# A change to a kernel

A Trainium2 kernel in Tile for eight cores. Each change is traced through the code before it is run; then its result is given, and at the end why.

## The inputs

From the reference program:

~~~python
kernel_name = 'mk_flamingo_gated_d1_seqx_r4_d4fdd2'
~~~

The reference program's inputs, by name, type and shape, before any split over the cores:

~~~text
x: bfloat16 [1, 2048, 256]
ctx_1024: bfloat16 [1, 1601, 256]
g_xattn: bfloat16 [1]
g_ffn: bfloat16 [1]
L0_ffn_gate_w: bfloat16 [256, 8]
L0_ffn_gate_b: bfloat16 [8]
L0_ffn_expert_w: bfloat16 [8, 256, 512]
L0_ffn_expert_b: bfloat16 [8, 512]
L0_ffn_out_w: bfloat16 [512, 256]
L0_ffn_out_b: bfloat16 [256]
~~~

## The kernel

This version passes the check below.

~~~python
import contextlib
from concourse import bass, mybir
from concourse.libnrt import PhysicalAddress
from concourse.replica_groups import get_dma_mask_from_physical, logical_to_physical_core_id
F32 = mybir.dt.float32
F16 = mybir.dt.float16
BF16 = mybir.dt.bfloat16
U32 = mybir.dt.uint32
ACTF = mybir.ActivationFunctionType
ALU = mybir.AluOpType
AX = mybir.AxisListType
ENG = mybir.EngineType
J = 13
LAST = 1601 - 12 * 128
CH = [(0, 5), (5, 9), (9, 13)]
PAIRS = [(0,), (1, 2), (3, 4), (5, 6), (7, 8), (9, 10), (11, 12)]
EPS = 1e-5
FIRST = [4, 1]
def input_shard_spec():
    ax = ("core_a", "core_b", "hbm")
    return {
        "x": (None, ax, None),
        "L0_ffn_expert_w": (ax, None, None),
    }
def kernel(tc, ins, outs):
    nc = tc.nc
    x, ctx = ins["x"], ins["ctx_1024"]
    out = outs[0]
    es = contextlib.ExitStack()
    with es:
        sb = es.enter_context(tc.sbuf_pool(name="sb", bufs=1))
        ps = es.enter_context(tc.psum_pool(name="ps", bufs=1))
        V, G, A_, P, SP = nc.vector, nc.gpsimd, nc.scalar, nc.tensor, nc.sync
        def S(shape, dt, name):
            return sb.tile(shape, dt, name=name)
        def PT(shape, dt):
            return ps.tile(shape, dt, name="pt", tag="t", bufs=2)
        def PS():
            return ps.tile([128, 2, 256], F32, name="pc", tag="s", bufs=3)
        def PW():
            return ps.tile([128, 2, 256], F32, name="pw", tag="w", bufs=1)
        xs = S([128, 2, 272], BF16, "xs")
        E = S([128, J, 272], BF16, "E")
        ew = S([128, 2, 512], BF16, "ew")
        ow = S([128, 4, 256], BF16, "ow")
        gw = S([128, 2, 8], BF16, "gw")
        gbb = S([128, 8], BF16, "gbb")
        eb = S([8, 512], BF16, "eb")
        ob = S([8, 256], BF16, "ob")
        gx = S([128, 1], BF16, "gx")
        gf = S([128, 1], BF16, "gf")
        ET = S([128, J, 2, 128], BF16, "ET")
        Wall = [S([128, 8, 256], BF16, "Wall%d" % c) for c in range(2)]
        Wme = [S([128, 256], BF16, "Wme%d" % c) for c in range(2)]
        stat = [S([128, 2, b - a], F32, "stat%d" % k) for k, (a, b) in enumerate(CH[:2])]
        stats = [S([128, 8, 2, b - a], F32, "stats%d" % k) for k, (a, b) in enumerate(CH[:2])]
        nl = CH[2][1] - CH[2][0]
        m2 = S([128, nl], F32, "m2")
        m2s = S([128, 8, nl], F32, "m2s")
        s2 = S([128, nl], F32, "s2")
        s2s = S([128, 8, nl], F32, "s2s")
        mine = [(stat[0][:, 0, :], stat[0][:, 1, :]), (stat[1][:, 0, :], stat[1][:, 1, :]), (m2[:], s2[:])]
        alls = [(stats[0][:, :, 0, :], stats[0][:, :, 1, :]), (stats[1][:, :, 0, :], stats[1][:, :, 1, :]), (m2s[:], s2s[:])]
        yme = S([128, 2, 256], BF16, "yme")
        yall = [S([128, 8, 256], BF16, "yall%d" % i) for i in range(2)]
        es.enter_context(tc.manual_schedule(engines={ENG.PE, ENG.Activation, ENG.DVE, ENG.Pool}))
        V.memset(E[64:128, 12, 0:256], 0.0)
        SP.dma_start(out=xs[:, :, 0:256], in_=x[0, :, :].rearrange("(p i) d -> p i d", i=2))
        for a, b in ((0, 4), (4, 8), (8, 12)):
            SP.dma_start(out=E[:, a:b, 0:256], in_=ctx[0, a * 128:b * 128, :].rearrange("(j p) d -> p j d", p=128))
        SP.dma_start(out=gf[:], in_=ins["g_ffn"][:].unsqueeze(0).to_broadcast([128, 1]))
        SP.dma_start(out=gx[:], in_=ins["g_xattn"][:].unsqueeze(0).to_broadcast([128, 1]))
        SP.dma_start(out=E[0:LAST, 12, 0:256], in_=ctx[0, 1536:1601, :])
        SP.dma_start(out=gw[:], in_=ins["L0_ffn_gate_w"][:, :].rearrange("(c p) e -> p c e", p=128))
        SP.dma_start(out=ew[:], in_=ins["L0_ffn_expert_w"][0, :, :].rearrange("(c p) h -> p c h", p=128))
        SP.dma_start(out=ow[:], in_=ins["L0_ffn_out_w"][:, :].rearrange("(c p) o -> p c o", p=128))
        SP.dma_start(out=eb[:], in_=ins["L0_ffn_expert_b"][:, :])
        SP.dma_start(out=ob[:], in_=ins["L0_ffn_out_b"][:].unsqueeze(0).to_broadcast([8, 256]))
        SP.dma_start(out=gbb[:], in_=ins["L0_ffn_gate_b"][:].unsqueeze(0).to_broadcast([128, 8]))
        with tc.collective(replica_groups=[list(range(8))],
                           shared_outs=[Wall[0][:], Wall[1][:], stats[0][:], stats[1][:], m2s[:], s2s[:], yall[0][:], yall[1][:]], sems=7) as cc:
            semW, semS0, semS1, semM2, semS2, semY0, semY1 = cc.sems
            px = [ps.tile([128, 512], F32, name="px0", tag="c0", bufs=1)]
            wz = S([128, 512], BF16, "wz")
            V.memset(wz[:], 0.0)
            def warm2(n):
                for _ in range(n):
                    P.matmul(scratch[:].rearrange("p a b -> p (a b)"), wz[:, 0:128], wz[:], start=True, stop=True)
            def warm(n, i=0):
                for _ in range(n):
                    P.matmul(px[i][:], wz[:, 0:128], wz[:], start=True, stop=True)
            mhalf = S([128, 2], F32, "mhalf")
            V.memset(mhalf[:], -0.5)
            tl = S([128, 1], F32, "tl")
            A_.activation(tl[:], mhalf[:, 0:1], ACTF.Exp)
            idb = S([128, 128], BF16, "idb")
            idh = S([128, 128], F16, "idh")
            G.memset(idb[:], 1.0)
            G.affine_select(out=idb[:], in_=idb[:], compare_op=ALU.is_equal, fill=0.0, base=0,
                            pattern=[[-1, 128]], channel_multiplier=1)
            M = S([128, 2, 256], BF16, "M")
            V.memset(M[:], -1.0 / 256.0)
            V.tensor_copy(idh[:], idb[:])
            for c in range(2):
                V.tensor_scalar(M[:, c, c * 128:(c + 1) * 128], idb[:], -1.0 / 256.0, None, ALU.add)
            warm(6)
            st1 = S([128, 2, 6], F32, "st1")
            mv1 = S([128, 2, 2], F32, "mv1")
            ve1 = S([128, 2], F32, "ve1")
            rs1 = S([128, 2], F32, "rs1")
            sd1 = S([128, 2], F32, "sd1")
            xn = S([128, 2, 256], F16, "xn")
            xnT = S([128, 2, 256], F16, "xnT")
            for i in range(2):
                V.bn_stats(st1[:, i, :], xs[:, i, 0:256])
            for i in range(2):
                V.bn_aggr(mv1[:, i, :], st1[:, i, :])
                V.tensor_scalar(ve1[:, i:i + 1], mv1[:, i, 1:2], EPS, None, ALU.add)
                G.tensor_tensor(rs1[:, i:i + 1], ve1[:, i:i + 1], mhalf[:, 0:1], ALU.pow)
            G.tensor_tensor(sd1[:], ve1[:], rs1[:], ALU.mult)
            iop = S([128, 1], F32, "iop")
            G.iota(iop[:], [[1, 1]], base=0, channel_multiplier=1, allow_small_or_imprecise_dtypes=True)
            iok = S([128, 1024], F16, "iok")
            G.iota(iok[:], [[1, 1024]], base=0, channel_multiplier=0, allow_small_or_imprecise_dtypes=True)
            Bp = S([128, 256], F16, "Bp")
            G.memset(Bp[:], 0.0)
            ioe = S([128, 128], F32, "ioe")
            G.iota(ioe[:], [[1, 128]], base=0, channel_multiplier=128, allow_small_or_imprecise_dtypes=True)
            def et(b, eng, tag="t"):
                js = PAIRS[b]
                pt = ps.tile([128, 2, 2, 128], BF16, name={"t": "pt", "s": "pc", "w": "pw"}[tag], tag=tag, bufs={"t": 2, "s": 3, "w": 1}[tag])
                for q, j in enumerate(js):
                    for c in range(2):
                        P.transpose(pt[:, q, c, :], E[:, j, c * 128:(c + 1) * 128], idb[:])
                n = len(js)
                (V.tensor_copy if eng == "v" else A_.copy)(ET[:, js[0]:js[0] + n, :, :], pt[:, 0:n])
            A = S([128, J, 256], F16, "A")
            maxes = {}
            def score(b, between=None):
                js = PAIRS[b]
                n = len(js)
                pc = PS()
                for q, j in enumerate(js):
                    for c in range(2):
                        P.matmul(pc[:, q, :], ET[:, j, c, :], xnT[:, c, :], start=(c == 0), stop=(c == 1))
                j = js[0]
                k = [k for k, (ja, jb) in enumerate(CH) if ja <= j < jb][0]
                o = j - CH[k][0]
                m, ss = mine[k]
                V.tensor_reduce(m[:, o:o + n], pc[:, 0:n, :], AX.X, ALU.max, negate=True)
                for q, j in enumerate(js):
                    A_.activation(A[:, j, :], pc[:, q, :], ACTF.Exp, bias=m[:, o + q:o + q + 1], accum_out=ss[:, o + q:o + q + 1])
                    if between is not None and q == 0:
                        between()
            def share(dst, src, sem, pat):
                inc = cc.remote_dma_broadcast_einops(dst, src, remote_sem=sem, repeat=pat)
                cc.wait_inc(sem, inc, acquire=[dst])
            tgx = S([128, 1], F32, "tgx")
            tgf = S([128, 1], F32, "tgf")
            ptx = [PT([128, 2, 128], F16), ps.tile([128, 2, 128], F16, name="px1", tag="c1", bufs=1)]
            def x_n(i):
                V.tensor_scalar(xn[:, i, :], xs[:, i, 0:256], mv1[:, i, 0:1], rs1[:, i:i + 1], ALU.subtract, ALU.mult)
            def x_T(i):
                for c in range(2):
                    P.transpose(ptx[i][:, c, :], xn[:, i, c * 128:(c + 1) * 128], idh[:])
                V.tensor_copy(xnT[:, :, i * 128:(i + 1) * 128], ptx[i][:])
            et(0, "a", "s")
            et(1, "a", "s")
            x_n(0)
            x_n(1)
            et(2, "a", "s")
            x_T(0)
            et(3, "a")
            x_T(1)
            px.append(ps.tile([128, 512], F32, name="px1", tag="c1", bufs=1))
            et(5, "v", "w")
            et(4, "a")
            A_.activation(tgf[:], gf[:], ACTF.Tanh)
            A_.activation(tgx[:], gx[:], ACTF.Tanh)
            score(0)
            score(1)
            et(6, "v")
            score(2)
            obg = S([8, 256], F32, "obg")
            G.tensor_scalar(obg[:], ob[:], tgf[0:8, :], None, ALU.mult)
            share(stats[0][:], stat[0][:], semS0, "R p k j -> S p R k j")
            score(3)
            pgc = PW()
            for c in range(2):
                for k in range(2):
                    P.matmul(pgc[:, 0, c * 8:(c + 1) * 8], M[:, k, c * 128:(c + 1) * 128], gw[:, k, :], start=(k == 0), stop=(k == 1))
            for h in range(4):
                P.matmul(pgc[:, 0, 16 + h * 8:24 + h * 8], eb[:, h * 128:(h + 1) * 128], idb[0:8, 0:8], start=True, stop=True)
            gwc = S([128, 2, 8], F16, "gwc")
            V.tensor_copy(gwc[:].rearrange("p c e -> p (c e)"), pgc[:, 0, 0:16])
            ebT = S([128, 4, 8], BF16, "ebT")
            V.tensor_copy(ebT[:].rearrange("p h e -> p (h e)"), pgc[:, 0, 16:48])
            score(4)
            share(stats[1][:], stat[1][:], semS1, "R p k j -> S p R k j")
            ewT = S([128, 2, 4, 128], F16, "ewT")
            pt2 = [ps.tile([128, 4, 128], F32, name="pt", tag="t", bufs=2) for _ in range(2)]
            def ew_T(c):
                for h in range(4):
                    for k in range(2):
                        P.matmul(pt2[c][:, h, :], ew[:, k, h * 128:(h + 1) * 128], M[:, k, c * 128:(c + 1) * 128], start=(k == 0), stop=(k == 1))
            def wprime(c):
                pw = PS()
                for h in range(4):
                    P.matmul(pw[:, 0, :], ewT[:, c, h, :], ow[:, h, :], start=(h == 0), stop=(h == 3))
                return pw
            wincs = []
            def wsend(c, pw):
                A_.activation(Wme[c][:], pw[:, 0, :], ACTF.Copy, scale=tgf[:])
                wincs.append(cc.remote_dma_broadcast_einops(Wall[c][:], Wme[c][:], remote_sem=semW, repeat="R p o -> S p R o"))
                if c == 1:
                    cc.wait_inc(semW, sum(wincs), acquire=[Wall[0][:], Wall[1][:]])
            ew_T(0)
            V.tensor_copy(ewT[:, 0], pt2[0][:])
            pg = PW()
            pgv = pg[:].rearrange("p a b -> p (a b)")[:, 0:15 * 8].rearrange("p (j e) -> p j e", e=8)
            A2 = S([128, J, 256], F16, "A2")
            wide = [jb - ja for ja, jb in CH]
            gm = [S([128, n], F32, "gm%d" % k) for k, n in enumerate(wide)]
            df = [S([128, 9, n], F32, "df%d" % k) for k, n in enumerate(wide)]
            ex = [S([128, 9, n], F32, "ex%d" % k) for k, n in enumerate(wide)]
            pr = [S([128, 8, n], F32, "pr%d" % k) for k, n in enumerate(wide)]
            Z = [S([128, n], F32, "Z%d" % k) for k, n in enumerate(wide)]
            rz = [S([128, n], F32, "rz%d" % k) for k, n in enumerate(wide)]
            sc = [S([128, n], F32, "sc%d" % k) for k, n in enumerate(wide)]
            def gmax(k):
                V.tensor_reduce(gm[k][:], alls[k][0].rearrange("p r j -> p j r"), AX.X, ALU.min)
            def diff(k):
                V.tensor_tensor(df[k][:, 0:8, :], gm[k][:].unsqueeze(1).to_broadcast([128, 8, wide[k]]), alls[k][0], ALU.subtract)
                V.tensor_tensor(df[k][:, 8, :], gm[k][:], mine[k][0], ALU.subtract)
            def expo(k):
                A_.activation(ex[k][:], df[k][:], ACTF.Exp)
            def prod(k):
                V.tensor_tensor(pr[k][:], ex[k][:, 0:8, :], alls[k][1], ALU.mult)
            def zsum(k):
                V.tensor_reduce(Z[k][:], pr[k][:].rearrange("p r j -> p j r"), AX.X, ALU.add)
            def recip(k):
                V.reciprocal(rz[k][:], Z[k][:])
            def scale(k):
                V.scalar_tensor_tensor(sc[k][:], rz[k][:], tgx[:], ex[k][:, 8, :], ALU.mult, ALU.mult)
            def a2(j, eng="v"):
                k = [k for k, (ja, jb) in enumerate(CH) if ja <= j < jb][0]
                f = sc[k][:, j - CH[k][0]:j - CH[k][0] + 1]
                if eng == "g":
                    G.tensor_scalar(A2[:, j, :], A[:, j, :], f, None, ALU.mult)
                elif eng == "a":
                    A_.activation(A2[:, j, :], A[:, j, :], ACTF.Copy, scale=f)
                else:
                    V.tensor_scalar(A2[:, j, :], A[:, j, :], f, None, ALU.mult)
            def att(j, i):
                P.matmul(px[i][:, 0:272], A2[:, j, i * 128:(i + 1) * 128], E[:, j, :], start=False, stop=(j == J - 1))
            def early():
                gmax(0)
                diff(0)
                expo(0)
            score(5, early)
            score(6)
            share(m2s[:], m2[:], semM2, "R p j -> S p R j")
            for j in range(J):
                for c in range(2):
                    P.matmul(pgv[:, j, :], ET[:, j, c, :], gwc[:, c, :], start=(c == 0), stop=(c == 1))
            for i in range(2):
                for c in range(2):
                    P.matmul(pgv[:, J + i, :], xnT[:, c, i * 128:(i + 1) * 128], gwc[:, c, :], start=(c == 0), stop=(c == 1))
            pw0 = wprime(0)
            ew_T(1)
            pb = PS()
            for h in range(4):
                P.matmul(pb[0:8, 0, :], ebT[:, h, :], ow[:, h, :], start=(h == 0), stop=(h == 3))
            xg = S([128, 2, 8], F32, "xg")
            prod(0)
            V.tensor_tensor(xg[:], pgv[:, J:J + 2, :], sd1[:].unsqueeze(2).to_broadcast([128, 2, 8]), ALU.mult)
            zsum(0)
            V.tensor_copy(E[:, :, 256:264], pgv[:, 0:J, :])
            G.tensor_copy(xs[:, :, 256:264], xg[:])
            G.tensor_tensor(xs[:, :, 264:272], xg[:], xs[:, :, 256:264], ALU.subtract)
            recip(0)
            V.tensor_tensor(E[:, :, 264:272], pgv[:, 0:J, :], E[:, :, 256:264], ALU.subtract)
            scale(0)
            for i in range(2):
                P.matmul(px[i][:, 0:272], idb[:], xs[:, i, :], start=True, stop=False)
            share(s2s[:], s2[:], semS2, "R p j -> S p R j")
            A_.copy(ewT[:, 1], pt2[1][:])
            gmax(1)
            a2(0)
            a2(3, "g")
            wsend(0, pw0)
            att(0, 0)
            att(0, 1)
            diff(1)
            expo(1)
            pw1 = wprime(1)
            a2(1)
            a2(2)
            a2(4, "a")
            wsend(1, pw1)
            for j in (1, 2):
                att(j, 0)
                att(j, 1)
            for j in (4, 3):
                att(j, 0)
                att(j, 1)
            prod(1)
            gmax(2)
            zsum(1)
            diff(2)
            expo(2)
            recip(1)
            scale(1)
            prod(2)
            a2(5)
            a2(7, "g")
            a2(8, "a")
            zsum(2)
            a2(6)
            recip(2)
            scale(2)
            for j in (5, 6, 8):
                att(j, 0)
                att(j, 1)
            att(7, 0)
            a2(9)
            a2(11, "a")
            a2(10)
            a2(12)
            V.scalar_tensor_tensor(Bp[0:8, :], pb[0:8, 0, :], tgf[0:8, :], obg[:], ALU.mult, ALU.add)
            nf = 9
            for j in (9, 10, 11, 12):
                att(j, 0)
            def T(shape, dt, name):
                return [S(shape, dt, name + str(i)) for i in range(2)]
            xh, xT = T([128, 256], F16, "xh"), T([128, 2, 128], F16, "xT")
            Ys = T([128, 8, 256], F16, "Ys")
            st, mv = S([128, 2, 6], F32, "st2"), S([128, 2, 2], F32, "mv2")
            ve, rs = S([128, 2], F32, "ve2"), S([128, 2], F32, "rs2")
            lsum, lg, mx = T([128, 8], F32, "lsum"), T([128, 8], F32, "lg"), T([128, 8], F32, "mx")
            ix, key, keyh = S([128, 2, 8], U32, "ix"), S([128, 2], F32, "key"), S([128, 2], F16, "keyh")
            dg, mkT = T([128, 8, 128], F16, "dg"), S([128, 2, 128], F16, "mkT")
            keyb = S([128, 128], F16, "keyb")
            mask = S([128, 8, 128], F16, "mask")
            xm = S([128, 2, 8, 128], F16, "xm")
            def to_h(i):
                if i == 0:
                    A_.copy(xh[i][:], px[i][:, 0:256])
                else:
                    A_.activation(xh[i][:], px[i][:, 0:256], ACTF.Copy, scale=rs[:, i:i + 1])
            def to_T(i):
                pt = PT([128, 2, 128], F16)
                for c in range(2):
                    P.transpose(pt[:, c, :], xh[i][:, c * 128:(c + 1) * 128], idh[:])
                A_.copy(xT[i][:], pt[:])
            def multiply(i, q, tag="s"):
                py = {"s": PS, "w": PW, "t": lambda: ps.tile([128, 2, 256], F32, name="pt", tag="t", bufs=2)}[tag]()
                for c in range(2):
                    P.matmul(py[:], xT[i][:, c, :], Wall[c][:, 2 * q:2 * q + 2, :], start=(c == 0), stop=(c == 1))
                return py
            def expert(i, q, tag="s"):
                py = multiply(i, q, tag)
                A_.copy(Ys[i][:, 2 * q:2 * q + 2, :], py[:])
            def pick(i, e, stop=False):
                P.matmul(px[i][:, 0:256], dg[i][:, e, :], Ys[i][:, e, :], start=False, stop=stop, skip_group_check=True)
            def bias(i, stop=False):
                P.matmul(px[i][:, 0:256], mkT[:, i, :], Bp[:], start=False, stop=stop, skip_group_check=True)
            def masks(a, b):
                V.tensor_tensor(mask[:, a:b, :], iok[:, a * 128:b * 128].rearrange("p (e t) -> p e t", t=128),
                                keyb[:].unsqueeze(1).to_broadcast([128, b - a, 128]), ALU.is_equal)
            def masked_x(a, b):
                V.tensor_tensor(xm[:, :, a:b, :], mask[:, a:b, :].unsqueeze(1).to_broadcast([128, 2, b - a, 128]),
                                xT[1][:].unsqueeze(2).to_broadcast([128, 2, b - a, 128]), ALU.mult)
            def masked_expert(e, stop=False):
                for c in range(2):
                    P.matmul(px[1][:, 0:256], xm[:, c, e, :], Wall[c][:, e, :], start=False, stop=(stop and c == 1), skip_group_check=True)
            def finish(i):
                A_.copy(yme[:, i, :], px[i][:, 0:256])
            to_h(0)
            V.bn_stats(st[:, 0, :], px[0][:, 0:256])
            for j in (7, 9, 10, 11, 12):
                att(j, 1)
            to_T(0)
            V.bn_stats(st[:, 1, :], px[1][:, 0:256])
            for i in range(2):
                V.bn_aggr(mv[:, i, :], st[:, i, :])
            V.tensor_scalar(ve[:], mv[:, :, 1], EPS, None, ALU.add)
            G.tensor_tensor(rs[:], ve[:], mhalf[:], ALU.pow)
            for i in range(2):
                V.tensor_reduce(lsum[i][:], px[i][:, 256:272].rearrange("p (h e) -> p e h", h=2), AX.X, ALU.add)
            expert(0, 0)
            to_h(1)
            expert(0, 1)
            for i in range(2):
                V.scalar_tensor_tensor(lg[i][:], lsum[i][:], rs[:, i:i + 1], gbb[:], ALU.mult, ALU.add)
            for i in range(2):
                V.max(mx[i][:], lg[i][:])
            for i in range(2):
                V.max_index(ix[:, i, :], mx[i][:], lg[i][:])
            V.tensor_scalar(key[:], ix[:, :, 0], 128.0, iop[:], ALU.mult, ALU.add)
            V.tensor_scalar(keyh[:], ix[:, :, 0], 128.0, iop[:], ALU.mult, ALU.add)
            V.tensor_scalar(dg[0][:].rearrange("p e t -> p (e t)"), iok[:], key[:, 0:1], rs[:, 0:1], ALU.is_equal, ALU.mult)
            py = multiply(0, 2)
            to_T(1)
            A_.copy(Ys[0][:, 4:6, :], py[:])
            expert(0, 3, "w")
            pk = ps.tile([128, 2, 128], F32, name="pt", tag="t", bufs=2)
            for i in (1, 0):
                P.matmul(pk[:, i, :], keyh[:, i:i + 1].to_broadcast([128, 128]), idh[:], start=True, stop=True)
            expert(1, 0, "t")
            V.tensor_copy(keyb[:], pk[:, 1, :])
            n = 2 * FIRST[1]
            V.tensor_scalar(dg[1][:, 0:n, :].rearrange("p e t -> p (e t)"), iok[:, 0:n * 128], key[:, 1:2], None, ALU.is_equal)
            masks(2, 4)
            masked_x(2, 4)
            V.tensor_tensor(mkT[:], pk[:], ioe[:].unsqueeze(1).to_broadcast([128, 2, 128]), ALU.is_equal)
            masks(4, 8)
            masked_x(4, 6)
            masked_x(6, 8)
            for e in range(6):
                pick(0, e)
            bias(0)
            pick(0, 6)
            pick(0, 7, True)
            finish(0)
            for e in range(2, 4):
                masked_expert(e)
            pick(1, 0)
            pick(1, 1)
            bias(1)
            for e in range(4, 8):
                masked_expert(e, e == 7)
            finish(1)
            ov = out[0, :, :].rearrange("(r p i) d -> p r i d", p=128, i=2)
            for arm in tc.SwitchCoreId([ENG.Pool, ENG.SP], n=128):
                rank = arm.logical % 8
                base = arm.logical - rank
                root = logical_to_physical_core_id(base)
                pa0 = PhysicalAddress.from_phys(root)
                if rank != 0:
                    mask = get_dma_mask_from_physical(int(arm) % 128, root)
                    for i, sm in enumerate((semY0, semY1)):
                        cc.remote_dma(yall[i][:, rank], yme[:, i], remote_sem=sm, pid=pa0.pnc, routing_id=pa0.rid, dma_engine_mask=mask)
                else:
                    n = sum(bin(get_dma_mask_from_physical(logical_to_physical_core_id(base + r), root)).count("1")
                            for r in range(1, 8))
                    cc.wait_inc(semY0, n, acquire=[yall[0][:]])
                    cc.wait_inc(semY1, n, acquire=[yall[1][:]])
                    for i in range(2):
                        nc.sync.dma_start(out=ov[:, 0, i], in_=yme[:, i])
                        nc.sync.dma_start(out=ov[:, 1:8, i], in_=yall[i][:, 1:8])
~~~

## The check

Each version is built for the chip and then run in the instruction-level simulator with its race detector on. The run must end, and the outputs must be finite and agree with the reference within bounds. A version can fail by a data race, a semaphore race, a deadlock, NaN or inf, wrong values, a read of memory that it has not written, or a refusal by the build. The simulator fills memory that was never written with NaN and refuses most reads of bytes that still belong to an earlier tile. Tile gives a tile its slot at its first write; tiles of one tag take their slots in the order in which the code first writes them, while other ready work may be reordered; a deadlock over slots is found when the kernel is built.

## Change 1, to the kernel above

~~~diff
--- before.py
+++ after.py
@@ -115,8 +115,8 @@
                 V.bn_stats(st1[:, i, :], xs[:, i, 0:256])
             for i in range(2):
                 V.bn_aggr(mv1[:, i, :], st1[:, i, :])
-                V.tensor_scalar(ve1[:, i:i + 1], mv1[:, i, 1:2], EPS, None, ALU.add)
-                G.tensor_tensor(rs1[:, i:i + 1], ve1[:, i:i + 1], mhalf[:, 0:1], ALU.pow)
+                G.tensor_scalar(rs1[:, i:i + 1], mv1[:, i, 1:2], EPS, -0.5, ALU.add, ALU.pow)
+            V.tensor_scalar(ve1[:], mv1[:, :, 1], EPS, None, ALU.add)
             G.tensor_tensor(sd1[:], ve1[:], rs1[:], ALU.mult)
             iop = S([128, 1], F32, "iop")
             G.iota(iop[:], [[1, 1]], base=0, channel_multiplier=1, allow_small_or_imprecise_dtypes=True)
@@ -175,9 +175,9 @@
             px.append(ps.tile([128, 512], F32, name="px1", tag="c1", bufs=1))
             et(5, "v", "w")
             et(4, "a")
+            score(0)
             A_.activation(tgf[:], gf[:], ACTF.Tanh)
             A_.activation(tgx[:], gx[:], ACTF.Tanh)
-            score(0)
             score(1)
             et(6, "v")
             score(2)
@@ -185,6 +185,12 @@
             G.tensor_scalar(obg[:], ob[:], tgf[0:8, :], None, ALU.mult)
             share(stats[0][:], stat[0][:], semS0, "R p k j -> S p R k j")
             score(3)
+            ewT = S([128, 2, 4, 128], F16, "ewT")
+            pt2 = [ps.tile([128, 4, 128], F32, name="pt", tag="t", bufs=2) for _ in range(2)]
+            def ew_T(c):
+                for h in range(4):
+                    for k in range(2):
+                        P.matmul(pt2[c][:, h, :], ew[:, k, h * 128:(h + 1) * 128], M[:, k, c * 128:(c + 1) * 128], start=(k == 0), stop=(k == 1))
             pgc = PW()
             for c in range(2):
                 for k in range(2):
@@ -195,14 +201,9 @@
             V.tensor_copy(gwc[:].rearrange("p c e -> p (c e)"), pgc[:, 0, 0:16])
             ebT = S([128, 4, 8], BF16, "ebT")
             V.tensor_copy(ebT[:].rearrange("p h e -> p (h e)"), pgc[:, 0, 16:48])
+            ew_T(0)
             score(4)
             share(stats[1][:], stat[1][:], semS1, "R p k j -> S p R k j")
-            ewT = S([128, 2, 4, 128], F16, "ewT")
-            pt2 = [ps.tile([128, 4, 128], F32, name="pt", tag="t", bufs=2) for _ in range(2)]
-            def ew_T(c):
-                for h in range(4):
-                    for k in range(2):
-                        P.matmul(pt2[c][:, h, :], ew[:, k, h * 128:(h + 1) * 128], M[:, k, c * 128:(c + 1) * 128], start=(k == 0), stop=(k == 1))
             def wprime(c):
                 pw = PS()
                 for h in range(4):
@@ -214,7 +215,6 @@
                 wincs.append(cc.remote_dma_broadcast_einops(Wall[c][:], Wme[c][:], remote_sem=semW, repeat="R p o -> S p R o"))
                 if c == 1:
                     cc.wait_inc(semW, sum(wincs), acquire=[Wall[0][:], Wall[1][:]])
-            ew_T(0)
             V.tensor_copy(ewT[:, 0], pt2[0][:])
             pg = PW()
             pgv = pg[:].rearrange("p a b -> p (a b)")[:, 0:15 * 8].rearrange("p (j e) -> p j e", e=8)
@@ -336,7 +336,7 @@
             xh, xT = T([128, 256], F16, "xh"), T([128, 2, 128], F16, "xT")
             Ys = T([128, 8, 256], F16, "Ys")
             st, mv = S([128, 2, 6], F32, "st2"), S([128, 2, 2], F32, "mv2")
-            ve, rs = S([128, 2], F32, "ve2"), S([128, 2], F32, "rs2")
+            rs = S([128, 2], F32, "rs2")
             lsum, lg, mx = T([128, 8], F32, "lsum"), T([128, 8], F32, "lg"), T([128, 8], F32, "mx")
             ix, key, keyh = S([128, 2, 8], U32, "ix"), S([128, 2], F32, "key"), S([128, 2], F16, "keyh")
             dg, mkT = T([128, 8, 128], F16, "dg"), S([128, 2, 128], F16, "mkT")
@@ -384,8 +384,7 @@
             V.bn_stats(st[:, 1, :], px[1][:, 0:256])
             for i in range(2):
                 V.bn_aggr(mv[:, i, :], st[:, i, :])
-            V.tensor_scalar(ve[:], mv[:, :, 1], EPS, None, ALU.add)
-            G.tensor_tensor(rs[:], ve[:], mhalf[:], ALU.pow)
+            G.tensor_scalar(rs[:], mv[:, :, 1], EPS, -0.5, ALU.add, ALU.pow)
             for i in range(2):
                 V.tensor_reduce(lsum[i][:], px[i][:, 256:272].rearrange("p (h e) -> p e h", h=2), AX.X, ALU.add)
             expert(0, 0)
@@ -410,18 +409,17 @@
             expert(1, 0, "t")
             V.tensor_copy(keyb[:], pk[:, 1, :])
             n = 2 * FIRST[1]
+            V.tensor_tensor(mkT[:, 0, :], pk[:, 0, :], ioe[:], ALU.is_equal)
+            masks(2, 4)
             V.tensor_scalar(dg[1][:, 0:n, :].rearrange("p e t -> p (e t)"), iok[:, 0:n * 128], key[:, 1:2], None, ALU.is_equal)
-            masks(2, 4)
             masked_x(2, 4)
-            V.tensor_tensor(mkT[:], pk[:], ioe[:].unsqueeze(1).to_broadcast([128, 2, 128]), ALU.is_equal)
             masks(4, 8)
+            V.tensor_tensor(mkT[:, 1, :], pk[:, 1, :], ioe[:], ALU.is_equal)
             masked_x(4, 6)
             masked_x(6, 8)
-            for e in range(6):
+            for e in range(8):
                 pick(0, e)
-            bias(0)
-            pick(0, 6)
-            pick(0, 7, True)
+            bias(0, True)
             finish(0)
             for e in range(2, 4):
                 masked_expert(e)
~~~

### Trace

**Step 1. The hunks.**
- Hunk 1: `ve1` and the DVE-then-Pool `rs1` chain become one Pool `tensor_scalar` (add, pow) per `i`. `ve1` is filled afterwards by one DVE op over [128, 2]. Buffers: `mv1`, `rs1`, `ve1`, `sd1`.
- Hunk 2: `score(0)` moves ahead of the two Tanh activations. Tag "s"; `tgf`, `tgx`.
- Hunks 3 to 5: `ewT`, `pt2` and `ew_T` are defined earlier, and `ew_T(0)` runs before `score(4)` instead of after `share(stats[1]...)`. Tag "t".
- Hunks 6 and 7: `ve` is dropped; `rs` is made by one Pool op from `mv`.
- Hunk 8: `mkT` is written in two halves, `dg[1]` moves after `masks(2, 4)`, and `bias(0, True)` becomes the last matmul of `px[0]`.

**Step 2. Is the new Pool operand form legal?** `G.tensor_scalar(rs1[:, i:i + 1], mv1[:, i, 1:2], EPS, -0.5, ALU.add, ALU.pow)` reads SBUF and writes SBUF, [128, 1] each, F32, with two immediates. The Trainium skill's GPSIMD page bars PSUM operands, and none is here: `mv1` and `rs1` come from `S`. Pool already runs `pow` in the earlier `tensor_tensor` and `tensor_scalar` with one scalar (`obg`), though the combination in one instruction is new; no printed line refuses it, and the Trainium skill does not say. The arithmetic is (var + 1e-5)^-0.5, the same value as before. The operand order is input op scalar, so the power is base var+eps, exponent -0.5. The base is positive because a variance plus EPS is positive, so no NaN.

**Step 3. Are all readers of `rs1`, `ve1`, `sd1` fed?** Trip i=0 writes `mv1[:, 0, :]` then `rs1[:, 0:1]`; trip i=1 does column 1. `V.tensor_scalar(ve1[:], mv1[:, :, 1], EPS, None, ALU.add)` takes a [128, 2] strided view, step 2 elements, into [128, 2]. Both `bn_aggr` writes precede it on DVE, with Tile's dependency for the same-engine read. `sd1` then reads both columns of `ve1` and `rs1`, each written. `x_n(i)` reads `rs1[:, i:i+1]`, which comes from Pool, a tracked dependency. Pool's wait on DVE and DVE's later wait on Pool: Pool's first needs `bn_aggr` 0, DVE's `x_n(0)` comes after everything DVE supplies to it. There is no loop.

**Step 4. Does `score(0)` before Tanh starve anything?** The Activation order is now the `et(4)` copy, two or one Exp, Tanh for `tgf`, Tanh for `tgx`. `PAIRS[0]` is `(0,)`, so n=1 and a single Exp is run, with bias `m[:, 0:1]` from the DVE reduce. DVE reaches that reduce after the `x_T` copies and the `et(5, "v", "w")` copy. PE reaches the matmuls after `et(4)`. None of these reads `tgf` or `tgx`. The first reader of `tgf` is `obg` on Pool, written after `score(2)`, and `tgx` is first read in `scale(0)`. Both writers stand earlier in the code. The table page lists tanh in `exp_and_others`, so the order does not alter values either way.

**Step 5. Tag "s" slots in `score(0)`.** First writes: `et(0)`, `et(1)`, `et(2)` take three slots, then `score(0)`, `score(1)`, `score(2)`. The relative order is unchanged, since Tanh touches no PSUM. `score(0)` takes the slot of `et(0)`, freed by an Activation copy issued long before.

**Step 6. Could the early `ew_T(0)` lock the "t" slots?** First writes on "t": `ptx[0]`, `et(3)`, `et(4)`, `et(6)`, `pt2[0]`, `pt2[1]`. Slots: 0, 1, 0, 1, 0, 1. `pt2[0]` needs the `et(4)` copy on Activation, which now precedes `score(0)`'s Exp. PE order is `score(3)`, the `pgc` matmuls, `ew_T(0)`, `score(4)`. At `ew_T(0)` PE can block only on that copy and on the `ew` load, and neither depends on anything PE issues after it. `pt2[1]` needs the `et(6)` copy by DVE, issued before `score(2)`'s reduce. The build finds no cycle here.

**Step 7. Does anything disturb `pt2[0]` before it is read?** The copy `V.tensor_copy(ewT[:, 0], pt2[0][:])` stays after `share(stats[1]...)`. In between PE writes only `score(4)`'s "s" tile. `pt2[0]` is 4×128×4 = 2048 bytes, one bank, so two live tiles never share it. Inside the bank each h opens with start and closes before the next h, so clearing the bits costs nothing. The next write into that slot is the later `to_T(0)` tile, after the release of `pt2[0]`. `M` and `ew` are written, by DVE and a load, before.

**Step 8. Names moved.** `wprime` uses `ewT`, `ew_T(1)` uses `pt2`, and `A_.copy(ewT[:, 1], pt2[1][:])` uses both; the definitions now stand earlier. The old definitions and the old `ew_T(0)` call are removed, so there is no double write. Tag "w" order stays `et(5)`, `pgc`, `pg`; `pgc` is released by the `ebT` copy before `pg`'s first write.

**Step 9. Is dropped `ve` read anywhere?** The two removed lines were its only uses. `rs[:]` is [128, 2] from `mv[:, :, 1]`, [128, 2], SBUF on both sides. Its readers `lg`, `to_h(1)` and `dg[0]` come later. `mhalf` still serves `tl`.

**Step 10. The `mkT` halves.** `V.tensor_tensor(mkT[:, 0, :], pk[:, 0, :], ioe[:], ALU.is_equal)` is [128, 128] against [128, 128], one PSUM tensor input, output SBUF F16. The PSUM page allows one PSUM tensor input on VectorE. `pk` columns 1 and 0 are both written by PE before. Half 1 reads `pk[:, 1, :]` after `masks(4, 8)`, so `pk` is held longer. Does a later "t" tile need its slot? Order: `to_T(0)`, `to_T(1)`, `pk`, `expert(1, 0, "t")`. The last takes the slot of `to_T(1)`, and no "t" tile follows, so nothing waits on `pk`.

**Step 11. DVE order near `dg[1]`.** `masks(2, 4)` reads `keyb`, written just above. `dg[1][:, 0:2, :]` reads `key` and 256 columns of `iok`; `pick(1, 0)` and `pick(1, 1)` read exactly e=0, 1. `masked_x(2, 4)` reads mask columns 2 to 3, written. `masks(4, 8)` covers the two later `masked_x` calls.

**Step 12. The end of `px[0]`.** The picks run e=0, 1 ... 4 ... 7, each `start=False, stop=False`, then `bias(0, True)`. All eight parts of `Ys[0]` come from `expert(0, 0)`, `expert(0, 1)`, the `py` copy and `expert(0, 3, "w")`. The sum is the same set of terms in another order. The Trainium skill states that `last_mm` has no effect on the accumulate bits, so moving the stop changes nothing on a chip; the picks and `bias` all carry `skip_group_check=True`. `finish(0)` reads after the bias. `bias(1)` reads `mkT[:, 1, :]`, written on DVE before `masked_x(4, 6)`; no DVE work before it waits on PE's tail.

**Step 13. Weighing.** Semaphores and remote sends are untouched in order and amount. The riskiest new access is the earlier write of `pt2[0]`, closed by the `et(4, "a")` copy that frees its slot on Activation before `score(0)`'s Exp. The fused add-pow on Pool leaves a small doubt about a build rule. The forecast is a pass.

Verdict before the run: it passes the check (chance of passing: 90 in 100).

### Result

The version was refused by the build.

~~~text
AssertionError: tensor_scalar on nc.gpsimd: op0=add and op1=pow must each be one of bypass, add, subtract, mult, max, min, is_equal, is_gt, is_ge, is_le, is_lt, the Pool engine's TENSOR_SCALAR op set (neuron-cc: NCC_IXCG966 "Instruction engine check failed (Pool)"; a bit-vector op pair is a Vector-engine-only form there, NCC_IBIR766). not_equal and the bit-vector ops run on nc.vector.tensor_scalar; divide, pow, mod and abs_max on neither engine's tensor_scalar
~~~

## Trying a fix

The message refuses a `tensor_scalar` on `nc.gpsimd` with op0=add and op1=pow: the Pool set it prints has add but no pow, and neither engine's `tensor_scalar` takes pow. Change 1 set this off with `G.tensor_scalar(rs1[:, i:i + 1], mv1[:, i, 1:2], EPS, -0.5, ALU.add, ALU.pow)`. The line `G.tensor_scalar(rs[:], mv[:, :, 1], EPS, -0.5, ALU.add, ALU.pow)` has the same slip. The passing kernel ran pow only through `G.tensor_tensor` with `mhalf`. A repair has to supply the power in that form, at both places. The add may stay a Pool `tensor_scalar`, so the sum goes into `rs1` or `rs` and is raised in place; moving the whole op to `V` would meet the same ban, and this way `ve` stays dropped and the wide `ve1` op stays.

~~~diff
--- before.py
+++ after.py
@@ -116,5 +116,6 @@
             for i in range(2):
                 V.bn_aggr(mv1[:, i, :], st1[:, i, :])
-                G.tensor_scalar(rs1[:, i:i + 1], mv1[:, i, 1:2], EPS, -0.5, ALU.add, ALU.pow)
+                G.tensor_scalar(rs1[:, i:i + 1], mv1[:, i, 1:2], EPS, None, ALU.add)
+                G.tensor_tensor(rs1[:, i:i + 1], rs1[:, i:i + 1], mhalf[:, 0:1], ALU.pow)
             V.tensor_scalar(ve1[:], mv1[:, :, 1], EPS, None, ALU.add)
             G.tensor_tensor(sd1[:], ve1[:], rs1[:], ALU.mult)
@@ -385,5 +386,6 @@
             for i in range(2):
                 V.bn_aggr(mv[:, i, :], st[:, i, :])
-            G.tensor_scalar(rs[:], mv[:, :, 1], EPS, -0.5, ALU.add, ALU.pow)
+            G.tensor_scalar(rs[:], mv[:, :, 1], EPS, None, ALU.add)
+            G.tensor_tensor(rs[:], rs[:], mhalf[:], ALU.pow)
             for i in range(2):
                 V.tensor_reduce(lsum[i][:], px[i][:, 256:272].rearrange("p (h e) -> p e h", h=2), AX.X, ALU.add)
~~~

Each Pool `tensor_scalar` now carries only add, which the printed set names, and pow runs in the `tensor_tensor` form that already passed. `mhalf` is [128, 2] and filled early. The new risk is the in-place power: input and output are the same elements, and Tile orders it after the add. No tile, slot or semaphore count changes. A fault in the moved `ew_T(0)`, `mkT` or `bias` lines could have been hidden, but their slots and orders appear sound. Chance of passing: 91 in 100.

The patched version passed the check.

The run confirms that the build accepts both mended places and that the outputs stay within bounds; the patched version was not run on a chip. The patch cures the fault for the check and adds no order beyond the data's own. It gives up the one-instruction add and power, now two Pool instructions at each place. The two hunks ran together, so neither is proven alone; no `pow` in a `tensor_scalar` is left. That a repair "has to" supply the power in the `G.tensor_tensor` form was put too strictly: the run shows that this form is enough, not that it is the only one.

## Why change 1 failed

The build's message gives the deciding rule: the ops that an instruction accepts are listed per instruction and per engine, and both ops of a pair have to be on the list. Before the change these lines were protected by their split: `V.tensor_scalar` did the add alone, and `G.tensor_tensor` took the power against `mhalf`.

On a chip. The build refuses this version, so no program exists and nothing reaches a chip.

The trace in hindsight. Step 2 went wrong. It asked whether the operand form is legal, checked memory, shape and dtype, and then closed on "Pool already runs `pow` in the earlier `tensor_tensor` and `tensor_scalar` with one scalar (`obg`)". That sentence misleads: `obg` uses `ALU.mult`, and every `ALU.pow` of the passing kernel is in a `G.tensor_tensor` against `mhalf`. An op accepted in one instruction was taken as accepted in another, and "no printed line refuses it" closed the step on the absence of a rule.

The passing code gave a warning: it kept a tile `mhalf` of -0.5 and a separate DVE add to feed a two-tensor `pow`, although `mhalf` also feeds `tl` and `ve1` also feeds `sd1`. Step 9 repeated the miss by checking shapes, memory, names and readers for `rs`, but not its ops. Step 13 then shrank the question to "a small doubt" and ranked `pt2[0]` as the riskiest access; the patched version kept the early `ew_T(0)` and passed. Step 4's "two or one Exp" should read one, since `PAIRS[0]` is `(0,)`.

To carry over. When a change moves an ALU op into another instruction or onto another engine, check it against the set that the instruction accepts on that engine; `pow` in a Pool `tensor_tensor` does not license it in a `tensor_scalar` on Pool or on VectorE.
